# A change to a kernel

A Trainium2 kernel in raw Bass. Each change is traced through the code before it is run; then its result is given, and at the end why.

## The inputs

The reference program's inputs, by name, type and shape:

~~~text
x: float32 [8, 128, 256]
ctx_2048: float32 [8, 128, 256]
L0_xattn_wq: float32 [256, 2048]
L0_xattn_wk: float32 [256, 512]
L0_xattn_wv: float32 [256, 512]
L0_xattn_wo: float32 [2048, 256]
L0_xattn_wk_ctx: float32 [256, 512]
L0_xattn_wv_ctx: float32 [256, 512]
L0_xattn_q_norm_w: float32 [128]
L0_xattn_k_norm_w: float32 [128]
L0_ffn_gate: float32 [8, 256]
L0_ffn_expert_bias: float32 [8]
L0_ffn_w1: float32 [8, 128, 256]
L0_ffn_w2: float32 [8, 256, 128]
L0_ffn_w3: float32 [8, 128, 256]
L0_ffn_shared_w1: float32 [128, 256]
L0_ffn_shared_w2: float32 [256, 128]
L0_ffn_shared_w3: float32 [128, 256]
~~~

## The kernel

This version passes the check below. Parts that the changes do not touch are left out, as marked.

~~~python
from contextlib import ExitStack
import concourse.bass as bass
from concourse import mybir
ALU = mybir.AluOpType
ACT = mybir.ActivationFunctionType
AX_X = mybir.AxisListType.X
F32 = mybir.dt.float32
BF16 = mybir.dt.bfloat16
FP16 = mybir.dt.float16
P = 128
ROPE_THETA = 10000.0
LN_EPS = 1e-5
RMS_EPS = 1e-6
MASKED = -1e30
X_SCALE = 2.0 ** 8
W_SCALE = 2.0 ** 8
# ... lines 17 to 22 left out
XW = X_SCALE * W_SCALE
# ... lines 24 to 32 left out
def xattn_moe_kernel(nc, x, ctx, wq, wk, wv, wo, wk_ctx, wv_ctx, q_norm_w, k_norm_w,
                     gate, expert_bias, w1, w2, w3, sh_w1, sh_w2, sh_w3, cos, sin_signed, out):
    B, L, D = x.shape
    DC = D // P
# ... lines 37 to 39 left out
    E, HID, _ = w1.shape
    TOP_K = 2
    GW = R * P
    NT = 2
    TT = B // NT
    TV = TT // 2
    assert L == P and HID == P and G == 4 and DC == 2 and GW == 512
    with ExitStack() as stack:
        def sb(name, shape, dt=F32):
            return stack.enter_context(nc.sbuf_tensor(name, shape, dt))
        def sem(name):
            return stack.enter_context(nc.semaphore(name))
        x_all = sb("x_all", [P, B, D])
# ... lines 53 to 77 left out
        ident = sb("ident", [P, P])
# ... lines 79 to 87 left out
        scale_w = sb("scale_w", [P, 1])
# ... lines 89 to 110 left out
        wvc_lo = sb("wvc_lo", [P, DC, G * P], FP16)
# ... lines 112 to 126 left out
        qT_hi = sb("qT_hi", [P, GW], FP16)
        qT_lo = sb("qT_lo", [P, GW], FP16)
# ... lines 129 to 133 left out
        kT_hi = sb("kT_hi", [P, G, 2, P], FP16)
        kT_lo = sb("kT_lo", [P, G, 2, P], FP16)
        v_hi = sb("v_hi", [P, 2, G * P], FP16)
        v_lo = sb("v_lo", [P, 2, G * P], FP16)
# ... lines 138 to 142 left out
        pT_hi = sb("pT_hi", [P, 2, GW], FP16)
        pT_lo = sb("pT_lo", [P, 2, GW], FP16)
        oT_hi = sb("oT_hi", [P, G, GW], FP16)
        oT_lo = sb("oT_lo", [P, G, GW], FP16)
        w1_32 = sb("w1_32", [P, E, D])
        w3_32 = w1_32
        w1_b = sb("w1_b", [P, E, D], BF16)
        w3_b = sb("w3_b", [P, E, D], BF16)
        w2_b = sb("w2_b", [P, E, DC, HID], BF16)
# ... lines 152 to 167 stand in the diff
        key = sb("key", [P, B, E])
        ahead = sb("ahead", [P, B, E, E])
# ... lines 170 to 173 left out
        silu_s = spare[:, 0:512]
        hid_s = spare[:, 512:1024]
# ... lines 176 to 178 left out
        xb = [h.bitcast(BF16).rearrange("p (c t d) -> p c t d", c=DC, t=TT) for h in xb_homes]
# ... lines 180 to 182 left out
        hid_e = wk32[:].rearrange("p c n -> p (c n)")[:, 0:512].bitcast(BF16).rearrange("p (a t) -> p a t", a=2)
        proj = [stack.enter_context(nc.psum_tensor(f"proj{i}", [P, 512], F32)) for i in range(2)]
        turn = stack.enter_context(nc.psum_tensor("turn", [P, 512], F32))
        sc_ps = stack.enter_context(nc.psum_tensor("sc_ps", [P, R, 2 * P], F32))
        pt_ps = stack.enter_context(nc.psum_tensor("pt_ps", [P, 2, 512], F32))
        o_ps = stack.enter_context(nc.psum_tensor("o_ps", [P, 512], F32))
# ... lines 189 to 203 left out
        d_sh = sem("d_sh")
        d_out = sem("d_out")
# ... lines 206 to 286 left out
        l2_aggr = sem("l2_aggr")
        l2_var = sem("l2_var")
# ... lines 289 to 298 stand in the diff
        g_step = sem("g_step")
        sh_up = sem("sh_up")
        sh_silu = sem("sh_silu")
        sh_hid = sem("sh_hid")
# ... lines 303 to 312 left out
        y_added = sem("y_added")
        def flat(ap):
            return ap.rearrange("p a b -> p (a b)")
        sc_a, sc_b = flat(sc_ps[:, 0:2, :]), flat(sc_ps[:, 2:4, :])
# ... lines 317 to 319 left out
        shared_banks = (o_ps[:], turn[:])
        gate_ps = (proj[1][:, 0:TT * E], turn[:, 0:TT * E])
        xn2_banks = (proj[1][:], turn[:], sc_a, sc_b)
        half_e = (slice(0, E // 2), slice(E // 2, E))
# ... lines 324 to 326 left out
        def tile_of(k, t):
            n, e = k // E, k % E
            return (xb[k % NB][:, :, t, :], xn2_all[:, n * TT + t, :].rearrange("p (c d) -> p c d", c=DC),
                    weight[:, n * TT + t, e:e + 1])
        block = stack.enter_context(nc.Block())
        quarter_heads = H // 4
        own_wo = slice(2 * quarter_heads, H)
# ... lines 334 to 336 left out
        def _(sp):
            xt = x.rearrange("b l d -> l b d")
            sp.dma_start(x_all[:, 0:1, :], xt[:, 0:1, :]).then_inc(d_x0, 16)
# ... lines 340 to 347 left out
            for g in range(G):
                cols = slice(g * GW, (g + 1) * GW)
                sp.dma_start(wq32[:, :, cols], parts(wq)[:, :, cols]).then_inc(d_wq[g], 16)
                if g == 1:
                    sp.dma_start(wvc[:], parts(wv_ctx)).then_inc(d_wvc, 16)
# ... lines 353 to 360 stand in the diff
            sp.wait_ge(in_turned, 1)
            sp.dma_start(ctx_b[:], ctx[1, :, :]).then_inc(d_ctx, 16)
            sp.wait_ge(w_lo, G + 1)
            sp.dma_start(wo32, parts(wo)).then_inc(d_wo, 16)
            def turn_up(dst, src):
                for half in half_e:
                    sp.dma_start_transpose(dst[:, half].rearrange("p e c n -> p (e c) n"),
                                           src[:, half].rearrange("p e d -> p (e d)")).then_inc(d_wT, 16)
            def turn_down():
                for half in half_e:
                    sp.dma_start_transpose(w2T[:, half].rearrange("p e (c q) -> p (e c) q", c=DC),
                                           w2_b[:, half].rearrange("p e c n -> p (e c n)")).then_inc(d_wT, 16)
            for b in range(B - 1):
# ... lines 374 to 394 left out
                                 w2.rearrange("e (c p) h -> p (e c) h", p=P)).then_inc(d_w2, 16)
                    turn_up(w3T, w3_b)
# ... lines 397 to 412 stand in the diff
            def copy(out_, in_, scale=1.0):
                return nc.scalar.activation(out_, in_, ACT.Copy, scale=scale)
            act.wait_ge(c_zero, 1)
            copy(warm[:], scale_x[:])
            def split_high(src, dst):
                copy(dst, src, W_SCALE).then_inc(w_hi, 1)
            def ln_high(nb):
# ... lines 420 to 422 left out
                elif not isinstance(nb, int) or nb:
                    act.wait_ge(d_xT, 16 * (nb - 1))
                copy(x_hi, xs[:]).then_inc(ln_hi, 1)
            def in_copies(nb):
                act.wait_ge(in_turned, nb + 1)
                copy(xT[:].rearrange("p a c t -> p (a c t)"), turn[:, 0:256].bitcast(FP16)).then_inc(xT_ready, 1)
                copy(flat(cT[:]), turn[:, 256:512], CW).then_inc(cT_ready, 1)
            def ctx_high(nb):
# ... lines 431 to 433 left out
                copy(c16[:, 0], ctx_b[:], C_SCALE).then_inc(c_high, 1)
            def wc_split(i):
                src, dst = ((wkc, wkc_hi), (wvc, wvc_hi[:]))[i]
# ... lines 437 to 439 left out
                copy(dst, src[:], W_SCALE).then_inc(wc_high, 1)
            def squares(bank, dst, junk, made, count, scale, signal):
                act.wait_ge(made, count)
                for h in range(4):
                    head = slice(h * P, (h + 1) * P)
                    last = nc.scalar.activation(junk[:, head], bank[:, head], ACT.Square, scale=scale,
                                                accum_out=dst[:, h:h + 1])
                last.then_inc(signal, 1)
            def kc_squares(nb):
                seen(act, kc_mean, nb)
                squares(turn, kc_ss, kc_junk, kc_proj, nb + 1, float(P) ** -0.5, kc_sq)
            def k_squares(nb):
                seen(act, k_mean, nb)
                squares(proj[1], k_ss, k_junk, k_t12, nb + 1, float(P) ** -0.5, k_sq)
# ... lines 454 to 457 left out
            def q_copy(b, g):
                act.wait_ge(q_turned, G * b + g + 1)
                copy(qT_hi[:], turn[:], Q_SCALE / XW).then_inc(q_high, 1)
            def kc_scale(nb):
                act.wait_ge(kc_root, nb + 1)
                seen(act, kc_turned, nb)
                for g in range(G):
                    cols = slice(g * P, (g + 1) * P)
                    last = copy(kc_n[:, cols], turn[:, cols], kc_r[:, g:g + 1])
                last.then_inc(kc_norm, 1)
            def kc_copy(nb):
                act.wait_ge(kc_turned, nb + 1)
                copy(kT_hi[:, :, 0, :], turn[:].rearrange("p (g t) -> p g t", g=G), kw_scaled[:]).then_inc(kc_high, 1)
            def k_copy(nb):
                act.wait_ge(k_turned, nb + 1)
                copy(kT_hi[:, :, 1, :], proj[0][:].rearrange("p (g t) -> p g t", g=G), K_SCALE).then_inc(k_high, 1)
            def vc_copy(b):
                act.wait_ge(vc_proj, b + 1)
                seen(act, pv_done, G * b)
                copy(v_hi[:, 0, :], proj[1][:], V_SCALE / CW).then_inc(vc_high, 1)
            def v_copy(b):
                act.wait_ge(v_proj, b + 1)
                seen(act, pv_done, G * b)
                copy(v_hi[:, 1, :], turn[:], V_SCALE / XW).then_inc(v_high, 1)
            def exps(b, g, between=()):
# ... lines 483 to 485 left out
                for h in range(R):
# ... lines 487 to 489 left out
                    last = nc.scalar.activation(probs[:, h, :], sc_ps[:, h, :], ACT.Exp, bias=nbias[:, h:h + 1],
                                                scale=q_r[:, g, h:h + 1], accum_out=den[:, h:h + 1])
# ... lines 492 to 494 left out
            def p_copy(u):
                act.wait_ge(p_turned, u + 1)
                for a in range(2):
                    copy(pT_hi[:, a, :], pt_ps[:, a, :], P_SCALE).then_inc(p_high, 1)
            def o_copy(u, g):
                act.wait_ge(pv_done, u + 1)
                copy(oT_hi[:, g, :], o_ps[:], O_SCALE / (P_SCALE * V_SCALE)).then_inc(o_high, 1)
            def wo_split(i):
                act.wait_ge(*((d_wo, 16) if i < 2 else (wo_scaled, 1)))
                heads = slice(i * quarter_heads, (i + 1) * quarter_heads)
# ... lines 505 to 512 stand in the diff
            split_high(wk32[:], wk_hi[:])
            act.wait_ge(d_wq[0], 16)
# ... lines 515 to 520 left out
            copy(kw_scaled[:], kw_col[:], K_SCALE).then_inc(c_kw, 1)
# ... lines 522 to 536 left out
            def row(b, first, last):
                for g in range(G):
                    u = G * b + g
                    if ahead_of(b, g, 1, last):
                        q_copy(*ahead_of(b, g, 1, last))
                    if g == 1 and first:
                        ln_high(b + 1)
                    if g or not first:
                        p_copy(u - 1)
                    exps(b, g, (kc_copy, k_copy) if g == 3 and not last else ())
                    if g == 1 and not first and not last:
                        ln_high(b + 1)
                    if g == 2 and not last:
                        kc_squares(b + 1)
                    if ahead_of(b, g, 2, last):
                        q_squares(*ahead_of(b, g, 2, last))
                    if first and g == 3:
                        wo_split(3)
                    if g == 0:
                        v_copy(b)
                    if (g or not first) and not (g == 3 and last):
                        o_copy(u - 1, (g - 1) % G)
                    if g == 2 and not last:
                        kc_scale(b + 1)
# ... lines 561 to 567 stand in the diff
                        vc_copy(b)
                    if g == 0 and not last:
                        ctx_high(b + 1)
                    if first and g == 1:
                        wo_split(0)
                        wo_split(1)
                    if first and g == 2:
                        wo_split(2)
            row(0, True, False)
# ... lines 577 to 589 stand in the diff
                    token_turned(act, k - NB)
                dst, src, w = tile_of(k, 0)
                copy(dst, src, w).then_inc(e_scaled3, 1)
            def e_act(k):
                act.wait_ge(e_up, k + 1)
                if k >= 2:
                    act.wait_ge(e_hid, k - 1)
# ... lines 597 to 603 stand in the diff
            o_copy(G * B - 1, G - 1)
            for k in range(LEAD - 1):
                e_scale(k)
# ... lines 607 to 613 stand in the diff
            for k in range(E * NT):
                e_act(k)
                if k + LEAD < E * NT:
# ... lines 617 to 622 left out
        def _(pool):
            nc.gpsimd.memset(ident[:], 0.0)
# ... lines 625 to 628 left out
            nc.gpsimd.memset(eps_k[:], RMS_EPS * XW ** 2)
            nc.gpsimd.memset(eps_kc[:], RMS_EPS * CW ** 2)
            nc.gpsimd.memset(eps_ln[:], LN_EPS)
            nc.gpsimd.memset(scale_x[:], X_SCALE)
            nc.gpsimd.memset(scale_w[:], W_SCALE)
            nc.gpsimd.memset(power[:], -0.5).then_inc(c_zero, 1)
            pool.wait_ge(c_zero, 1)
            for m in (ident, ident16, identb):
# ... lines 637 to 650 left out
            def ln_root(nb):
# ... lines 652 to 654 left out
                nc.gpsimd.tensor_tensor(ln_rs[:], ln_r1[:], scale_x[:], ALU.mult).then_inc(ln_rstd, 1)
            def ln_low(nb):
# ... lines 657 to 661 left out
                nc.gpsimd.tensor_tensor(x_lo, xs[:], x_hi, ALU.subtract).then_inc(ln_lo, 1)
# ... lines 663 to 671 left out
            def k_scale(nb):
# ... lines 673 to 675 left out
                nc.gpsimd.tensor_tensor(k_rot[:].rearrange("p (g d) -> p g d", g=G),
                                        k_sum[:].rearrange("p (g d) -> p g d", g=G),
                                        k_r[:].unsqueeze(2).broadcast_to([P, G, P]), ALU.mult).then_inc(k_norm, 1)
# ... lines 679 to 691 left out
            for w, c, s in ((kw_sb, k_cos, k_sin), (qw_sb, q_cos, q_sin)):
                nc.gpsimd.tensor_tensor(c[:], cos_sb[:], w[:], ALU.mult)
                nc.gpsimd.tensor_tensor(s[:, 0:HW], sin_sb[:, 0:HW], w[:, HW:P], ALU.mult)
                nc.gpsimd.tensor_tensor(s[:, HW:P], sin_sb[:, HW:P], w[:, 0:HW], ALU.mult).then_inc(c_tab, 1)
# ... lines 696 to 706 left out
            def row(b, first, last, cast=None):
                for g in range(G):
                    if g == 1 and not last:
                        ln_low(b + 1)
                    if (g in (0, 3) or first) and ahead_of(b, g, 2, last):
                        q_add(*ahead_of(b, g, 2, last))
                    if g == 0 and first:
                        ln_root(b + 1)
                    if g == 2 and not last:
                        kc_roots(b + 1)
                    if ahead_of(b, g, 2, last):
                        if g in (1, 2) and not first:
                            q_add(*ahead_of(b, g, 2, last))
                        if g != 2:
                            q_roots(*ahead_of(b, g, 2, last))
                    if g == 0 and not first and not last:
                        ln_root(b + 1)
                    if g == 1 and not first:
                        l2_root(b - 1)
                    if g == 2 and not last:
                        k_roots(b + 1)
                        k_scale(b + 1)
                        q_roots(b + 1, 0)
                    if first and g == 1:
                        pool.wait_ge(d_wo, 16)
                        nc.gpsimd.tensor_tensor(wo32[:, own_wo, :], wo32[:, own_wo, :],
                                                scale_w[:].unsqueeze(2).broadcast_to([P, H // 2, D]),
                                                ALU.mult).then_inc(wo_scaled, 1)
                    if first and g == 3:
                        pool.wait_ge(wo_high, 4)
                        nc.gpsimd.tensor_tensor(wo_lo[:, own_wo, :], wo32[:, own_wo, :], wo_hi[:, own_wo, :],
                                                ALU.subtract).then_inc(wo_low2, 1)
                    if cast:
                        for i in cast_slots[g]:
                            cast(i)
            row(0, True, False)
            cast_slots = ((0,), (1,), (), (2, 3))
            quarter = E // 4
            w2_32 = w1_32[:].rearrange("p e (c h) -> p e c h", c=DC)
            def cast_to(dst, src, loaded, signal):
                def quarter_cast(i):
                    if i == 0:
                        pool.wait_ge(loaded, 16)
                    e = slice(i * quarter, (i + 1) * quarter)
                    nc.gpsimd.tensor_copy(dst[:, e], src[:, e]).then_inc(signal, 1)
                return quarter_cast
# ... lines 753 to 759 stand in the diff
                n, e = k // E, k % E
                pool.wait_ge(g_weight, n + 1)
                if k >= NB:
                    token_turned(pool, k - NB)
                tiles = slice(n * TT + TV, (n + 1) * TT)
                nc.gpsimd.tensor_tensor(xb[k % NB][:, :, TV:TT, :].rearrange("p c t d -> p t c d"),
                                        xn2_all[:, tiles, :].rearrange("p t (c d) -> p t c d", c=DC),
                                        weight[:, tiles, e:e + 1].unsqueeze(3).broadcast_to([P, TT - TV, DC, P]),
                                        ALU.mult).then_inc(e_scaled2, 1)
# ... lines 769 to 772 left out
            for k in range(3, E * NT):
                e_scale(k)
        @block.vector
        def _(dve):
            def ln_stats(nb):
                dve.wait_ge(d_x0 if isinstance(nb, int) and nb == 0 else d_x, 16)
                nc.vector.bn_stats(ln_st[:], x_all[:, nb, :]).then_inc(ln_stat, 1)
            def ln_gather(nb):
                nc.vector.bn_aggr(ln_mv[:], ln_st[:]).then_inc(ln_aggr, 1)
            def ln_scale(nb):
                dve.wait_ge(ln_rstd, nb + 1)
                seen(dve, ln_lo, nb)
                nc.vector.tensor_scalar(xs[:], x_all[:, nb, :], ln_mv[:, 0:1], ln_rs[:, 0:1],
                                        ALU.subtract, ALU.mult).then_inc(ln_xs, 1)
            def split_low(src, hi, lo, made):
                dve.wait_ge(w_hi, made)
                nc.vector.scalar_tensor_tensor(out=lo, in0=src, scalar=W_SCALE, in1=hi, op0=ALU.mult,
                                               op1=ALU.subtract).then_inc(w_lo, 1)
            def rotate(bank, t1, t2, c, s, signal):
                v = bank[:].rearrange("p (h d) -> p h d", d=P)
                halves = bank[:].rearrange("p (h s d) -> p h s d", s=2, d=P // 2)
                nc.vector.tensor_tensor(t1[:].rearrange("p (h d) -> p h d", d=P), v,
                                        c[:].unsqueeze(1).broadcast_to([P, 4, P]), ALU.mult)
                nc.vector.tensor_tensor(
                    t2[:].rearrange("p (h s d) -> p h s d", s=2, d=P // 2), halves[:, :, ::-1, :],
                    s[:].rearrange("p (s d) -> p s d", s=2).unsqueeze(1).broadcast_to([P, 4, 2, P // 2]),
                    ALU.mult).then_inc(signal, 1)
            def low(lo, src, scale, hi):
                return nc.vector.scalar_tensor_tensor(out=lo, in0=src, scalar=scale, in1=hi, op0=ALU.mult,
                                                      op1=ALU.subtract)
            def ctx_low(nb):
                dve.wait_ge(c_high, nb)
                low(c16[:, 1], ctx_b[:], C_SCALE, c16[:, 0]).then_inc(c_low16, 1)
            def wc_split(i):
                src, hi, lo = ((wkc, wkc_hi, wkc_lo), (wvc, wvc_hi[:], wvc_lo[:]))[i]
                dve.wait_ge(wc_high, i + 1)
                low(lo, src[:], W_SCALE, hi).then_inc(wc_low, 1)
# ... lines 810 to 817 left out
            def q_low(b, g):
                dve.wait_ge(q_high, G * b + g + 1)
                low(qT_lo[:], turn[:], Q_SCALE / XW, qT_hi[:]).then_inc(q_ready, 1)
            def vc_low(b):
                dve.wait_ge(vc_high, b + 1)
                low(v_lo[:, 0, :], proj[1][:], V_SCALE / CW, v_hi[:, 0, :]).then_inc(vc_ready, 1)
            def v_low(b):
                dve.wait_ge(v_high, b + 1)
                low(v_lo[:, 1, :], turn[:], V_SCALE / XW, v_hi[:, 1, :]).then_inc(v_ready, 1)
            def o_low(u, g):
                dve.wait_ge(o_high, u + 1)
                low(oT_lo[:, g, :], o_ps[:], O_SCALE / (P_SCALE * V_SCALE), oT_hi[:, g, :]).then_inc(o_ready, 1)
            def wo_split(i):
                dve.wait_ge(wo_high, i + 1)
                heads = slice(i * quarter_heads, (i + 1) * quarter_heads)
                low(wo_lo[:, heads, :], wo32[:, heads, :], W_SCALE, wo_hi[:, heads, :]).then_inc(wo_low, 1)
# ... lines 834 to 841 left out
            def q_turn(b, g):
# ... lines 843 to 845 left out
                rotate(proj[g % 2], q_t1, q_t2, q_cos, q_sin, q_t12)
            def scores_max(b, g):
# ... lines 848 to 853 left out
                nc.vector.tensor_tensor(nbias[:], nmax[:], q_r[:, g, :], ALU.mult).then_inc(s_bias, 1)
            def normalise(b, g):
# ... lines 856 to 859 left out
                for h in range(R):
                    last = nc.vector.tensor_scalar(probs[:, h, :], probs[:, h, :], rden[:, h:h + 1], None, ALU.mult)
                last.then_inc(s_probs, 1)
            def p_low(u):
                for a in range(2):
                    dve.wait_ge(p_high, 2 * u + 1 + a)
                    low(pT_lo[:, a, :], pt_ps[:, a, :], P_SCALE, pT_hi[:, a, :]).then_inc(p_ready, 1)
            def residual(b):
                dve.wait_ge(wo_done, b + 1)
                nc.vector.scalar_tensor_tensor(out=x_all[:, b, :], in0=proj[0][:, 0:D],
                                               scalar=1.0 / (O_SCALE * W_SCALE), in1=x_all[:, b, :], op0=ALU.mult, op1=ALU.add).then_inc(x1_ready, 1)
                dve.wait_ge(d_x, 16)
                dve.wait_ge(x1_ready, b + 1)
                nc.vector.bn_stats(ln2_st[:], x_all[:, b, :]).then_inc(l2_stat, 1)
# ... lines 874 to 876 left out
            def second_norm(b):
                dve.wait_ge(l2_rstd, b + 1)
                nc.vector.tensor_scalar(xn2_all[:, b, :], x_all[:, b, :], ln2_mv[:, 0:1], ln2_rs[:, 0:1],
# ... lines 880 to 887 stand in the diff
            ln_scale(0)
            split_low(wk32[:], wk_hi[:], wk_lo[:], 1)
# ... lines 890 to 904 left out
            def row(b, first, last):
                for g in range(G):
                    u = G * b + g
# ... lines 908 to 913 stand in the diff
                        split_low(wv32[:], wv_hi[:], wv_lo[:], G + 2)
                    if ahead_of(b, g, 1, last):
                        q_low(*ahead_of(b, g, 1, last))
                    if g == 1 and not first and not last:
                        ln_scale(b + 1)
                    if g or not first:
                        p_low(u - 1)
                    if g == 2 and not first:
# ... lines 922 to 924 left out
                    if g == 0 and not last:
                        ln_stats(b + 1)
# ... lines 927 to 932 stand in the diff
                    normalise(b, g)
                    if g == 3 and first:
# ... lines 935 to 939 left out
                    if g == 1 and not first:
                        residual(b - 1)
                    if g == 1 and first:
# ... lines 943 to 949 stand in the diff
                    if g == 0:
                        vc_low(b)
                    if g == 0 and not last:
                        ctx_low(b + 1)
            row(0, True, False)
            with dve.Fori(1, B - 1) as b:
                row(b, False, False)
            row(B - 1, False, True)
# ... lines 958 to 962 left out
            def router(n, part):
                ts = slice(n * TT, (n + 1) * TT)
                if part == 0:
                    dve.wait_ge(g_exp, n + 1)
                    then_wait(nc.vector.tensor_scalar(r_den[:, ts], r_exp[:, ts], 1.0, None, ALU.add))
                    then_wait(nc.vector.reciprocal(score[:, ts], r_den[:, ts]))
                    then_wait(nc.vector.tensor_tensor(key[:, ts], score[:, ts],
                                                      bias_sb[:].unsqueeze(1).broadcast_to([P, TT, E]), ALU.add))
                if part == 1:
                    rival = key[:, ts].unsqueeze(2).broadcast_to([P, TT, E, E])
                    own = key[:, ts].unsqueeze(3).broadcast_to([P, TT, E, E])
                    nc.vector.tensor_tensor(tied[:, ts], rival, own, ALU.is_equal)
                    then_wait(nc.vector.tensor_tensor(ahead[:, ts], rival, own, ALU.is_gt))
                if part == 2:
                    then_wait(nc.vector.tensor_tensor(tied[:, ts], tied[:, ts],
                                                      lower[:].unsqueeze(1).broadcast_to([P, TT, E, E]), ALU.mult))
                    then_wait(nc.vector.tensor_tensor(ahead[:, ts], ahead[:, ts], tied[:, ts], ALU.add))
                if part == 3:
                    then_wait(nc.vector.tensor_reduce(rank[:, ts], ahead[:, ts], AX_X, ALU.add))
                    nc.vector.scalar_tensor_tensor(out=weight[:, ts], in0=rank[:, ts], scalar=TOP_K - 0.5,
                                                   in1=score[:, ts], op0=ALU.is_lt,
                                                   op1=ALU.mult).then_inc(g_weight, 1)
            def e_scale(k):
# ... lines 986 to 988 left out
                dst, src, w = tile_of(k, 1)
                nc.vector.tensor_scalar(dst, src, w, None, ALU.mult).then_inc(e_scaled, 1)
            def e_hidden(k):
                dve.wait_ge(e_silu, k + 1)
                seen(dve, e_down, k - 1 - (k - 1) // E)
                nc.vector.tensor_tensor(hid_e[:, k % 2, :], up_banks(k)[1], silu_e[:, k % 2, :],
                                        ALU.mult).then_inc(e_hid, 1)
            dve.wait_ge(c_low, 1)
            dve.wait_ge(d_sh, 80)
# ... lines 998 to 1002 left out
            o_low(G * B - 1, G - 1)
            e_scale(0)
# ... lines 1005 to 1016 stand in the diff
                    rows = slice(n * TT + 2 * i, n * TT + 2 * i + 2)
                    nc.vector.tensor_tensor(x_all[:, rows, :], proj[i][:].rearrange("p (t d) -> p t d", d=D),
# ... lines 1019 to 1024 stand in the diff
                    router(1, 0)
# ... lines 1026 to 1029 left out
                if k + LEAD < E * NT:
# ... lines 1031 to 1034 left out
        def _(pe):
            def project(bank, hi, lo, cols, signal):
                n = 0
                for a, w in ((0, hi), (0, lo), (1, hi)):
                    for c in range(DC):
                        last = nc.tensor.matmul(bank[:], xT[:, a, c, :], w[:, c, cols], start=(n == 0),
                                                stop=(n == 3 * DC - 1))
                        n += 1
                last.then_inc(signal, 1)
            def project_ctx(b, bank, w, hi, lo, signal):
# ... lines 1045 to 1048 left out
                for i, (a, w) in enumerate(terms):
                    for c in range(DC):
                        last = nc.tensor.matmul(bank[:], a[:, c, :], w[:, c, :], start=(i == 0 and c == 0),
                                                stop=(i == len(terms) - 1 and c == DC - 1))
                last.then_inc(signal, 1)
            def turn_inputs():
# ... lines 1055 to 1057 left out
                x16 = turn[:, 0:256].bitcast(FP16)
                for a, src in enumerate((x_hi, x_lo)):
                    for c in range(DC):
                        nc.tensor.transpose(x16[:, (a * DC + c) * P:(a * DC + c + 1) * P],
                                            src[:, c * P:(c + 1) * P], ident16[:])
                for c in range(DC):
                    last = nc.tensor.transpose(turn[:, 256 + c * P:256 + (c + 1) * P], ctx_b[:, c * P:(c + 1) * P],
                                               ident[:])
# ... lines 1066 to 1134 left out
            def scores(b, g):
                u = G * b + g
                def product(a, w, h, start):
                    nc.tensor.matmul(sc_ps[:, h, :], a[:, h * P:(h + 1) * P],
                                     w[:, g, :, :].rearrange("p a t -> p (a t)"),
                                     start=start, stop=False, skip_group_check=True)
# ... lines 1141 to 1156 left out
                for h in range(R):
                    product(qT_hi, kT_lo, h, False)
                    last = nc.tensor.matmul(sc_ps[:, h, P:2 * P], identb[:], causal[:], start=False,
                                            stop=(h % 2 == 1), skip_group_check=True)
                last.then_inc(s_done, 1)
            def turn_probs(b, g):
# ... lines 1163 to 1165 left out
                for a in range(2):
                    for h in range(R):
                        last = nc.tensor.transpose(pt_ps[:, a, h * P:(h + 1) * P], probs[:, h, a * P:(a + 1) * P],
                                                   ident[:])
                last.then_inc(p_turned, 1)
            def mix(u, g):
                seen(pe, o_ready, u)
                for a in range(2):
                    pe.wait_ge(p_ready, 2 * u + 1 + a)
                    for i, (v, p) in enumerate(((v_hi, pT_hi), (v_lo, pT_hi), (v_hi, pT_lo))):
# ... lines 1176 to 1178 left out
            def out_quarter(g):
                if g == 0:
# ... lines 1181 to 1186 stand in the diff
                        last = nc.tensor.matmul(proj[0][:, 0:D], o[:, g, (h % R) * P:(h % R + 1) * P], w[:, h, :],
                                                start=(h == 0 and i == 0), stop=(h == H - 1 and i == 2))
                if g == G - 1:
                    last.then_inc(wo_done, 1)
            def out_proj(b):
# ... lines 1192 to 1195 left out
                for h in range(H):
                    if h == H - R:
                        pe.wait_ge(o_ready, G * b + G)
                    for i, (o, w) in enumerate(((oT_hi, wo_hi), (oT_hi, wo_lo), (oT_lo, wo_hi))):
                        last = nc.tensor.matmul(proj[0][:, 0:D], o[:, h // R, (h % R) * P:(h % R + 1) * P],
                                                w[:, h, :], start=(h == 0 and i == 0), stop=(h == H - 1 and i == 2))
                last.then_inc(wo_done, 1)
            def turn_down_gate():
                pe.wait_ge(d_sh, 80)
                pe.wait_ge(x1_ready, B - 1)
                for c in range(DC):
                    nc.tensor.transpose(proj[0][:, c * P:(c + 1) * P], sh2[:, c, :], ident[:])
                for c in range(DC):
# ... lines 1209 to 1220 stand in the diff
                for c in range(DC):
                    for t in range(2):
                        last = nc.tensor.transpose(xn2_banks[i][:, (2 * c + t) * P:(2 * c + t + 1) * P],
                                                   xn2_all[:, 2 * i + t, c * P:(c + 1) * P], ident[:])
                last.then_inc(n_turned[i], 1)
# ... lines 1226 to 1236 stand in the diff
                    nc.tensor.matmul(o_ps[:, 0:P], identb[:], causal[:], start=True, stop=True)
            pe.wait_ge(c_ready, 1)
# ... lines 1239 to 1256 left out
            def row(b, first, last):
                for g in range(G):
                    u = G * b + g
                    scores(b, g)
                    if ahead_of(b, g, 1, last):
                        q_turn(*ahead_of(b, g, 1, last), last)
                    if g or not first:
                        turn_probs(b, g)
                    if first and g < 2:
                        pe.wait_ge(w_lo, g + 4)
                    if ahead_of(b, g, 2, last):
                        q(*ahead_of(b, g, 2, last))
                    if g == 3 and not last:
                        kc_turn(b + 1)
                        k_turn(b + 1)
                    if g == 2 and not last:
                        kc(b + 1)
                        k(b + 1)
                    if g == 0:
                        vc(b)
                        if not first:
                            mix(u - 1, G - 1)
                        else:
                            pe.wait_ge(w_lo, G + 2)
                        v(b)
                    if g == 1:
                        if not first:
                            out_proj(b - 1)
                        pe.wait_ge(vc_ready, b + 1)
                        pe.wait_ge(v_ready, b + 1)
                    if g == 2 and last:
                        turn_down_gate()
# ... lines 1289 to 1297 stand in the diff
            with pe.Fori(1, B - 1) as b:
                row(b, False, False)
# ... lines 1300 to 1306 stand in the diff
            out_quarter(2)
            out_quarter(3)
            def expert_up(k):
# ... lines 1310 to 1312 left out
                if k < 2:
                    pe.wait_ge(n_ready[2 + k], 1)
                for bank, w in zip(up_banks(k), (w1T, w3T)):
                    for c in range(DC):
                        last = nc.tensor.matmul(bank, w[:, k % E, c, :], xbT[k % NX][:, c, :], start=(c == 0),
                                                stop=(c == DC - 1))
                last.then_inc(e_up, 1)
# ... lines 1320 to 1327 stand in the diff
                if k % E < E - 1:
                    last.then_inc(e_down, 1)
            def shared_up(n):
# ... lines 1331 to 1339 stand in the diff
                    pe.wait_ge(x1_ready, B)
# ... lines 1341 to 1351 stand in the diff
            expert_up(0)
            turn_xn2(3, (s_exp, U))
            shared_down(0)
# ... lines 1355 to 1361 left out
            for k in range(2, E - 1):
                expert_down(k)
# ... lines 1364 to 1371 stand in the diff
_INS = ['x', 'ctx_2048', 'L0_xattn_wq', 'L0_xattn_wk', 'L0_xattn_wv', 'L0_xattn_wo', 'L0_xattn_wk_ctx',
        'L0_xattn_wv_ctx', 'L0_xattn_q_norm_w', 'L0_xattn_k_norm_w', 'L0_ffn_gate', 'L0_ffn_expert_bias',
        'L0_ffn_w1', 'L0_ffn_w2', 'L0_ffn_w3', 'L0_ffn_shared_w1', 'L0_ffn_shared_w2', 'L0_ffn_shared_w3']
def rotary_tables(tokens, width):
# ... lines 1376 to 1378 left out
    freqs = np.outer(np.arange(tokens, dtype=f32), inv).astype(f32)
# ... lines 1380 to 1400 left out
~~~

## The check

Each version is built for the chip and then run in the instruction-level simulator with its race detector on. The run must end, and the outputs must be finite and agree with the reference within bounds. A version can fail by a data race, a semaphore race, a deadlock, NaN or inf, wrong values, a read of memory that it has not written, or a refusal by the build. The simulator fills memory that was never written with NaN and refuses most reads of bytes that still belong to an earlier tile.

## Change 1, to the kernel above

~~~diff
--- before.py
+++ after.py
@@ -152,16 +152,18 @@
         w1T = sb("w1T", [P, E, DC, HID], BF16)
         w3T = sb("w3T", [P, E, DC, HID], BF16)
         w2T = sb("w2T", [P, E, D], BF16)
-        sh1 = sb("sh1", [P, D])
-        sh3 = sb("sh3", [P, D])
+        sh13 = sb("sh13", [P, 2, D])
+        sh13_h = sb("sh13_h", [P, 2, 2, D], FP16)
         sh2 = sb("sh2", [P, DC, HID])
-        sh13T = sb("sh13T", [P, 2, DC, HID])
+        sh13T = sb("sh13T", [P, 2, 2, DC, HID], FP16)
         sh2T = sb("sh2T", [P, D])
         gate_sb = sb("gate_sb", [E, D])
-        gateT = sb("gateT", [P, DC, E])
+        gate_hi = sb("gate_hi", [P, DC, E], FP16)
+        gate_lo = sb("gate_lo", [P, DC, E], FP16)
         bias_sb = sb("bias_sb", [P, E])
         lower = sb("lower", [P, E, E])
-        xn2T = sb("xn2T", [P, DC, B * P])
+        xn2T_hi = sb("xn2T_hi", [P, DC, B * P], FP16)
+        xn2T_lo = sb("xn2T_lo", [P, DC, B * P], FP16)
         r_exp = sb("r_exp", [P, B, E])
         r_den = sb("r_den", [P, B, E])
         score = sb("score", [P, B, E])
@@ -289,10 +291,15 @@
         l2_rstd = sem("l2_rstd")
         l2_done = sem("l2_done")
         t_sh2 = sem("t_sh2")
-        t_sh13 = sem("t_sh13")
         r_sh2 = sem("r_sh2")
-        r_sh13 = sem("r_sh13")
+        gate_high = sem("gate_high")
+        gate_ready = sem("gate_ready")
+        sh_scaled = sem("sh_scaled")
+        sh_high = sem("sh_high")
+        sh_low = sem("sh_low")
+        d_shT = sem("d_shT")
         n_turned = [sem(f"n_turned{i}") for i in range(B // 2)]
+        n_high = [sem(f"n_high{i}") for i in range(B // 2)]
         n_ready = [sem(f"n_ready{i}") for i in range(B // 2)]
         g_logit = sem("g_logit")
         g_exp = sem("g_exp")
@@ -353,8 +360,8 @@
                     sp.dma_start(wv32[:], parts(wv)).then_inc(d_wv, 16)
             sp.dma_start(x_all[:, 1:B, :], xt[:, 1:B, :]).then_inc(d_x, 16)
             sp.dma_start(w1_32[:], w1.rearrange("e h d -> h e d")).then_inc(d_w1, 16)
-            sp.dma_start(sh1[:], sh_w1).then_inc(d_sh, 16)
-            sp.dma_start(sh3[:], sh_w3).then_inc(d_sh, 16)
+            sp.dma_start(sh13[:, 0], sh_w1).then_inc(d_sh, 16)
+            sp.dma_start(sh13[:, 1], sh_w3).then_inc(d_sh, 16)
             sp.dma_start(sh2[:], parts(sh_w2)).then_inc(d_sh, 16)
             sp.dma_start(gate_sb[:], gate).then_inc(d_sh, 16)
             sp.dma_start(bias_sb[:], expert_bias.partition_broadcast(P)).then_inc(d_sh, 16)
@@ -397,16 +404,21 @@
                 if b == 3:
                     sp.wait_ge(w2_cast, 4)
                     turn_down()
+                if b == 4:
+                    sp.wait_ge(sh_high, 1)
+                    sp.wait_ge(sh_low, 1)
+                    sp.dma_start_transpose(sh13T[:].rearrange("p s a c h -> p (s a c) h"),
+                                           sh13_h[:].rearrange("p s a d -> p (s a d)")).then_inc(d_shT, 16)
             for k in range(E * NT):
                 for scaled in (e_scaled, e_scaled2, e_scaled3):
                     sp.wait_ge(scaled, k + 1)
                 seen(sp, e_up, k - NX + 1)
                 sp.dma_start_transpose(xbT[k % NX].rearrange("p c (t n) -> p (c t) n", t=TT),
                                        xb[k % NB].rearrange("p c t d -> p (c t d)")).then_inc(d_xbT[k % NX], 16)
-            with sp.Fori(0, B // 2) as i:
+            for i in range(B // 2):
                 sp.wait_ge(y_added, i + 1)
-                sp.dma_start(out.rearrange("b l d -> l b d")[:, bass.ds(i * 2, 2), :],
-                             x_all[:, bass.ds(i * 2, 2), :]).then_inc(d_out, 16)
+                sp.dma_start(out.rearrange("b l d -> l b d")[:, 2 * i:2 * i + 2, :],
+                             x_all[:, 2 * i:2 * i + 2, :]).then_inc(d_out, 16)
             sp.wait_ge(d_out, 16 * (B // 2))
         @block.scalar
         def _(act):
@@ -505,8 +517,8 @@
                 copy(wo_hi[:, heads, :], wo32[:, heads, :], W_SCALE if i < 2 else 1.0).then_inc(wo_high, 1)
             def xn_copy(i):
                 act.wait_ge(n_turned[i], 1)
-                copy(xn2T[:, :, i * 2 * P:(i + 1) * 2 * P],
-                     xn2_banks[i].rearrange("p (c t) -> p c t", c=DC)).then_inc(n_ready[i], 1)
+                copy(xn2T_hi[:, :, i * 2 * P:(i + 1) * 2 * P],
+                     xn2_banks[i].rearrange("p (c t) -> p c t", c=DC), X_SCALE).then_inc(n_high[i], 1)
             ln_high(0)
             in_copies(0)
             act.wait_ge(d_wk, 16)
@@ -561,7 +573,7 @@
                         k_squares(b + 1)
                     if g == 2 and last:
                         act.wait_ge(t_sh2, 1)
-                        copy(gateT[:].rearrange("p c e -> p (c e)"), proj[0][:, D:D + DC * E])
+                        copy(flat(gate_hi[:]), proj[0][:, D:D + DC * E], W_SCALE).then_inc(gate_high, 1)
                         copy(sh2T[:], proj[0][:, 0:D]).then_inc(r_sh2, 1)
                         xn_copy(1)
                     if g == 0:
@@ -577,13 +589,10 @@
             with act.Fori(1, B - 1) as b:
                 row(b, False, False)
             row(B - 1, False, True)
-            def turned(dst, bank, made, signal, blocks="p e c n -> p (e c n)"):
-                act.wait_ge(made, 1)
-                copy(dst.rearrange(blocks), bank).then_inc(signal, 1)
             def gate_exp(n):
                 act.wait_ge(g_logit, n + 1)
                 nc.scalar.activation(flat(r_exp[:, n * TT:(n + 1) * TT, :]), gate_ps[n], ACT.Exp,
-                                     scale=-1.0).then_inc(g_exp, 1)
+                                     scale=-1.0 / XW).then_inc(g_exp, 1)
             def e_scale(k):
                 act.wait_ge(g_weight, k // E + 1)
                 if k >= NB:
@@ -597,7 +606,6 @@
                 nc.scalar.activation(silu_e[:, k % 2, :], up_banks(k)[0], ACT.Silu).then_inc(e_silu, 1)
             o_copy(G * B - 2, G - 2)
             gate_exp(0)
-            turned(sh13T[:], turn[:], t_sh13, r_sh13, "p a c n -> p (a c n)")
             xn_copy(2)
             p_copy(G * B - 1)
             nc.scalar.activation(warm[:], scale_x[:], ACT.Silu)
@@ -607,7 +615,7 @@
             def shared_silu(n):
                 act.wait_ge(sh_up, n + 1)
                 seen(act, sh_hid, n)
-                nc.scalar.activation(silu_s, shared_banks[0], ACT.Silu).then_inc(sh_silu, 1)
+                nc.scalar.activation(silu_s, shared_banks[0], ACT.Silu, scale=1.0 / XW).then_inc(sh_silu, 1)
             shared_silu(0)
             xn_copy(3)
             e_scale(LEAD - 1)
@@ -753,7 +761,21 @@
             row(1, False, False, cast_to(w1_b, w1_32, d_w1, w1_cast))
             row(2, False, False, cast_to(w3_b, w1_32, d_w3, w3_cast))
             row(3, False, False, cast_to(w2_b, w2_32, d_w2, w2_cast))
-            with pool.Fori(4, B - 1) as b:
+            def shared_split(i):
+                if i == 0:
+                    pool.wait_ge(d_sh, 80)
+                    nc.gpsimd.tensor_tensor(flat(sh13[:]), flat(sh13[:]), scale_w[:].broadcast_to([P, 2 * D]),
+                                            ALU.mult).then_inc(sh_scaled, 1)
+                if i == 1:
+                    pool.wait_ge(sh_scaled, 1)
+                    nc.gpsimd.tensor_copy(sh13_h[:, 0], sh13[:]).then_inc(sh_high, 1)
+                if i == 2:
+                    pool.wait_ge(sh_high, 1)
+                    nc.gpsimd.tensor_tensor(sh13_h[:, 1], sh13[:], sh13_h[:, 0],
+                                            ALU.subtract).then_inc(sh_low, 1)
+            cast_slots = ((0,), (1,), (), (2,))
+            row(4, False, False, shared_split)
+            with pool.Fori(5, B - 1) as b:
                 row(b, False, False)
             row(B - 1, False, True)
             def e_scale(k):
@@ -880,8 +902,17 @@
                                         ALU.subtract, ALU.mult).then_inc(l2_done, 1)
             def xn_copy(i):
                 dve.wait_ge(n_turned[i], 1)
-                nc.vector.tensor_copy(xn2T[:, :, i * 2 * P:(i + 1) * 2 * P],
-                                      xn2_banks[i].rearrange("p (c t) -> p c t", c=DC)).then_inc(n_ready[i], 1)
+                nc.vector.tensor_scalar(xn2T_hi[:, :, i * 2 * P:(i + 1) * 2 * P],
+                                        xn2_banks[i].rearrange("p (c t) -> p c t", c=DC), X_SCALE, None,
+                                        ALU.mult).then_inc(n_high[i], 1)
+            def xn_low(i):
+                dve.wait_ge(n_high[i], 1)
+                tokens = slice(i * 2 * P, (i + 1) * 2 * P)
+                low(xn2T_lo[:, :, tokens], xn2_banks[i].rearrange("p (c t) -> p c t", c=DC), X_SCALE,
+                    xn2T_hi[:, :, tokens]).then_inc(n_ready[i], 1)
+            def gate_split():
+                dve.wait_ge(gate_high, 1)
+                low(flat(gate_lo[:]), proj[0][:, D:D + DC * E], W_SCALE, flat(gate_hi[:])).then_inc(gate_ready, 1)
             ln_stats(0)
             dve.wait_ge(ln_stat, 1)
             ln_gather(0)
@@ -908,6 +939,9 @@
                     if g == 1 and first:
                         ln_scale(b + 1)
                     scores_max(b, g)
+                    if g == 3 and last:
+                        xn_low(1)
+                        o_low(u - 2, 1)
                     if g == 3 and first:
                         wo_split(0)
                     if first and g == 0:
@@ -927,6 +961,7 @@
                         dve.wait_ge(ln_stat, b + 2)
                     if g == 2 and last:
                         xn_copy(0)
+                        xn_low(0)
                     if g == 3 and not last:
                         kc_low(b + 1)
                         k_low(b + 1)
@@ -943,7 +978,9 @@
                         wc_split(1)
                     if g == 0:
                         v_low(b)
-                    if g or not first:
+                    if g == 2 and last:
+                        gate_split()
+                    elif g or not first:
                         o_low(u - 1, (g - 1) % G)
                     if g == 2 and not last:
                         k_add(b + 1)
@@ -1005,12 +1042,14 @@
             e_scale(1)
             residual(B - 1)
             e_scale(2)
+            xn_low(2)
             second_norm(B - 1)
             e_scale(3)
             def shared_hidden(n):
                 dve.wait_ge(sh_silu, n + 1)
                 seen(dve, e_down, n)
-                nc.vector.tensor_tensor(hid_s, shared_banks[1], silu_s, ALU.mult).then_inc(sh_hid, 1)
+                nc.vector.scalar_tensor_tensor(out=hid_s, in0=shared_banks[1], scalar=1.0 / XW, in1=silu_s,
+                                               op0=ALU.mult, op1=ALU.mult).then_inc(sh_hid, 1)
             def add_out(n):
                 for i in range(2):
                     dve.wait_ge(y_down, 2 * n + i + 1)
@@ -1019,6 +1058,7 @@
                                             x_all[:, rows, :], ALU.add).then_inc(y_added, 1)
             shared_hidden(0)
             e_scale(LEAD - 1)
+            xn_low(3)
             for k in range(E * NT):
                 e_hidden(k)
                 if k == 1:
@@ -1181,6 +1221,7 @@
                     pe.wait_ge(wo_low2, 1)
                     pe.wait_ge(wo_low, 2)
                     pe.wait_ge(r_sh2, 1)
+                    pe.wait_ge(gate_ready, 1)
                 pe.wait_ge(o_ready, G * (B - 1) + g + 1)
                 for h in range(g * R, (g + 1) * R):
                     for i, (o, w) in enumerate(((oT_hi, wo_hi), (oT_hi, wo_lo), (oT_lo, wo_hi))):
@@ -1209,12 +1250,6 @@
                     last = nc.tensor.transpose(proj[0][:, D + c * E:D + (c + 1) * E], gate_sb[:, c * P:(c + 1) * P],
                                                ident[0:E, 0:E])
                 last.then_inc(t_sh2, 1)
-            def turn_shared():
-                for a, src in enumerate((sh1, sh3)):
-                    for c in range(DC):
-                        last = nc.tensor.transpose(turn[:, (a * DC + c) * P:(a * DC + c + 1) * P],
-                                                   src[:, c * P:(c + 1) * P], ident[:])
-                last.then_inc(t_sh13, 1)
             def turn_xn2(i, free):
                 pe.wait_ge(*free)
                 pe.wait_ge(l2_done, 2 * i + 2)
@@ -1226,11 +1261,13 @@
             def logits(n):
                 for i in (2 * n, 2 * n + 1):
                     pe.wait_ge(n_ready[i], 1)
+                pe.wait_ge(gate_ready, 1)
                 for t in range(TT):
-                    for c in range(DC):
-                        last = nc.tensor.matmul(gate_ps[n][:, t * E:(t + 1) * E],
-                                                xn2T[:, c, (n * TT + t) * P:(n * TT + t + 1) * P],
-                                                gateT[:, c, :], start=(c == 0), stop=(c == DC - 1))
+                    tokens = slice((n * TT + t) * P, (n * TT + t + 1) * P)
+                    for i, (a, w) in enumerate(((xn2T_hi, gate_hi), (xn2T_hi, gate_lo), (xn2T_lo, gate_hi))):
+                        for c in range(DC):
+                            last = nc.tensor.matmul(gate_ps[n][:, t * E:(t + 1) * E], a[:, c, tokens], w[:, c, :],
+                                                    start=(i == 0 and c == 0), stop=(i == 2 and c == DC - 1))
                 last.then_inc(g_logit, 1)
             def keep_warm(count):
                 for _ in range(count):
@@ -1289,9 +1326,8 @@
                         turn_xn2(0, (q_sq, G * B))
                         turn_xn2(1, (q_ready, G * B))
                     if g == 3 and last:
-                        pe.wait_ge(r_sh2, 1)
+                        out_quarter(0)
                         logits(0)
-                        turn_shared()
                     if g:
                         mix(u - 1, g - 1)
             row(0, True, False)
@@ -1300,7 +1336,6 @@
             row(B - 1, False, True)
             U = G * B
             turn_xn2(2, (s_exp, U))
-            out_quarter(0)
             turn_probs(B, 0)
             out_quarter(1)
             mix(U - 1, G - 1)
@@ -1320,8 +1355,11 @@
             def expert_down(k):
                 pe.wait_ge(e_hid, k + 1)
                 for t in range(TT):
+                    if k == E and t % 2 == 0:
+                        pe.wait_ge(y_added, t // 2 + 1)
                     last = nc.tensor.matmul(proj[t // 2][:, (t % 2) * D:(t % 2 + 1) * D],
-                                            hid_e[:, k % 2, t * P:(t + 1) * P], w2T[:, k % E, :], start=False,
+                                            hid_e[:, k % 2, t * P:(t + 1) * P], w2T[:, k % E, :],
+                                            start=(k == E and t % 2 == 0),
                                             stop=(k % E == E - 1 and t % 2 == 1), skip_group_check=True)
                     if k % E == E - 1 and t % 2 == 1:
                         last.then_inc(y_down, 1)
@@ -1331,9 +1369,11 @@
                 for a, bank in enumerate(shared_banks):
                     if n and a:
                         pe.wait_ge(g_exp, 2)
-                    for c in range(DC):
-                        last = nc.tensor.matmul(bank, sh13T[:, a, c, :], xn2T[:, c, n * TT * P:(n + 1) * TT * P],
-                                                start=(c == 0), stop=(c == DC - 1))
+                    tokens = slice(n * TT * P, (n + 1) * TT * P)
+                    for i, (w, x2) in enumerate(((0, xn2T_hi), (1, xn2T_hi), (0, xn2T_lo))):
+                        for c in range(DC):
+                            last = nc.tensor.matmul(bank, sh13T[:, w, a, c, :], x2[:, c, tokens],
+                                                    start=(i == 0 and c == 0), stop=(i == 2 and c == DC - 1))
                 last.then_inc(sh_up, 1)
             def shared_down(n):
                 if n == 0:
@@ -1341,11 +1381,9 @@
                     pe.wait_ge(g_exp, 1)
                 pe.wait_ge(sh_hid, n + 1)
                 for t in range(TT):
-                    if n and t % 2 == 0:
-                        pe.wait_ge(y_added, t // 2 + 1)
                     nc.tensor.matmul(proj[t // 2][:, (t % 2) * D:(t % 2 + 1) * D], hid_s[:, t * P:(t + 1) * P],
-                                     sh2T[:], start=(t % 2 == 0), stop=False, skip_group_check=True)
-            pe.wait_ge(r_sh13, 1)
+                                     sh2T[:], start=(n == 0 and t % 2 == 0), stop=False, skip_group_check=True)
+            pe.wait_ge(d_shT, 16)
             shared_up(0)
             pe.wait_ge(p_ready, 2 * U)
             pe.wait_ge(d_wT, wT_landed)
@@ -1364,8 +1402,9 @@
                 expert_up(k + 2)
             expert_down(E - 1)
             expert_up(E + 1)
-            shared_down(1)
             for k in range(E, E * NT):
+                if k == E * NT - 1:
+                    shared_down(1)
                 expert_down(k)
                 if k + 2 < E * NT:
                     expert_up(k + 2)
~~~

### Trace

1. Hunks in order.
- Buffers: `sh1`/`sh3` become `sh13` and `sh13_h` (FP16). `sh13T`, `gateT` and `xn2T` become FP16 high/low forms.
- Semaphores: `t_sh13` and `r_sh13` go. `gate_high`, `gate_ready`, `sh_scaled`, `sh_high`, `sh_low`, `d_shT` and four `n_high` come.
- SP: loads into `sh13`, a DMA transpose at `b == 4`, and the output loop unrolled.
- ACT: `xn_copy` writes `xn2T_hi`, the gate copy signals `gate_high`, `turned` goes, and `1/XW` scales come.
- Pool: `shared_split` in row 4; `Fori` starts at 5.
- DVE: `xn_low`, `gate_split`, a moved `o_low`, and a scaled `shared_hidden`.
- PE: `out_quarter(0)` moves into the last row, `turn_shared` goes, three-term logits and shared up come, and `shared_down(1)` moves behind `expert_down(E*NT-2)`.

2. Sizes. Four `xn2_banks`, one per pair of rows, give B = 8, TT = 4 and D = 256. `sh1` + `sh3` were 2048 bytes per partition and `sh13` is 2048. `sh13T` stays 2*2*2*128*2 = 2048, `xn2T_hi` + `xn2T_lo` stay 8192, and the gate is equal. Only `sh13_h` adds 2048. The growth is small. Semaphores grow by 8; the list spans about 124 lines.

3. Shared weights. Is `d_sh` still 80? Five DMAs of 16 give 80. Pool row 4 uses `cast_slots = ((0,), (1,), (), (2,))`, read by `row` when it is called. Call 0 scales and increments `sh_scaled`; call 1 waits for it, writes `sh13_h[:, 0]` and increments `sh_high`; call 2 waits for that and writes `sh13_h[:, 1]`. Each instruction stays on its own partitions as well. The DMA waits for both. It moves 1024 FP16 columns in 8 blocks of 128 into `p (s a c) h`, which matches `sh13T[:, w, a, c, :]`. It is issued from SP like the other transposes, so it is one stream. `pe.wait_ge(d_shT, 16)` stands before `shared_up(0)`.

4. Can the SP wait at `b == 4` starve a row? It needs Pool row 4, g = 3. The printed `b == 3` case waits for `w2_cast` 4 from Pool row 3, g = 3, so the lag is equal and only one iteration later. Lines 374 to 394, the rest of that loop, are left out; nothing printed closes a cycle.

5. Arithmetic. `xn2T` carries X_SCALE, the gate and shared weights W_SCALE, so the products carry XW. `gate_exp` uses `-1.0 / XW`, the silu `1.0 / XW`, and the hidden product scales its up bank by `1.0 / XW`. High*high, high*low and low*high are present in both products. Engine inputs from PSUM number one per DVE instruction and all new outputs lie in SBUF, so the operands are legal.

6. Do the `xn2` banks survive until `xn_low`? Bank 0 (`proj[1]`): `xn_copy(0)`, then `xn_low(0)` behind `n_high[0]`. Bank 1 (`turn`): ACT copy, then DVE in g = 3 behind `n_high[1]`. The next PE writers are `logits(0)`, which waits for `n_ready[0]` and `n_ready[1]`, and `shared_up(0)` after it. Banks 2 and 3: `expert_up(0)` waits for `n_ready[2]` and `expert_up(1)` for `n_ready[3]`. Both increments now come from `xn_low`, so they cover the second read.

7. Last row, progress. At g = 2 DVE reaches `gate_split()`, waiting for ACT's gate copy, which needs `t_sh2`. PE issues `turn_down_gate()` and both `turn_xn2` before `mix(u - 1, 1)`. That mix needs `o_ready` u-1, supplied by the `o_low` of g = 1. At g = 3 DVE does `scores_max`, `xn_low(1)` and `o_low(u - 2, 1)`. PE's `out_quarter(0)` needs `o_ready` G*(B-1)+1 = 29, already there. `mix(30, 2)` needs `o_ready` 30, which that moved `o_low` gives. No cycle.

8. After the rows. DVE `xn_low(2)` follows `residual(B - 1)`, which needs `out_quarter(3)`; PE issues that before `expert_up(0)`. `turn_xn2(3)` needs `l2_done` 8 from `second_norm(B - 1)`, which follows `xn_low(2)` without needing PE. `xn_low(3)` follows `shared_hidden(0)`, and ACT copies bank 3 after `shared_silu(0)`. Closed.

9. Accumulation of the second half. `expert_down(E)` starts `proj[0]` at t = 0 and `proj[1]` at t = 2, each behind `y_added` 1 or 2. At t = 1 and 3 the bits are clear, so the matmul overwrites, as the Trainium skill's PSUM page states. `shared_down(1)` then adds with no start, and the final `expert_down` stops and signals `y_down`. `hid_s` is written by `shared_hidden(1)` before `sh_hid` 2, for which PE waits.

10. `proj[0]` around the gate. After `turn_down_gate` ACT runs `copy(flat(gate_hi[:]), proj[0][:, D:D + DC * E], W_SCALE).then_inc(gate_high, 1)` and next `copy(sh2T[:], proj[0][:, 0:D]).then_inc(r_sh2, 1)`. DVE runs `dve.wait_ge(gate_high, 1)` and then `low(..., proj[0][:, D:D + DC * E], ...)`. Does anything order the DVE read against ACT's second read? `gate_high` fires at the end of the first copy, before the second ends. `gate_split` does not wait for `r_sh2`, and ACT does not wait for `gate_ready`. Only PE waits for both, in `out_quarter(0)`. The `sh2T` copy and `gate_split` are therefore unordered.

11. Does it matter, since both only read and the columns differ? `proj[0]` is [P, 512] F32, exactly one 2 KiB bank, and both reads span all 128 partitions. The Trainium skill's PSUM page says that a ScalarE read together with a VectorE read of one bank and quadrant collides, disjoint columns included. The other printed pairs of these engines stay apart: `k_squares` waits for `k_t12`, the end of the DVE reads, `v_low` waits for the only ACT copy of its bank, and `p_copy` signals once per bank. Before the change DVE read nothing from the gate columns, so this overlap is new.

12. Weighing. The shared transposes, the high/low products, the moved `o_low` and the moved `shared_down(1)` all close. The one open pair is ACT's `sh2T` copy against DVE's `gate_split` on the bank of `proj[0]`. It is unordered on every schedule; whether the reads meet in time depends on when DVE arrives, and whether the detector counts two reads is not shown. The forecast is a PSUM bank conflict there, with a pass as the alternative if only writes count.

Verdict before the run: it fails with a data race (chance of passing: 46 in 100).

### Result

The version failed with a data race.

~~~text
PsumBankConflict: PSUM bank conflict (core 0): DVE READ(proj0) and the earlier Activation READ(proj0) both use PSUM bank 0, partitions 0-31, and nothing orders them: the earlier instruction is Activation instruction #535 and engine DVE is only synchronized with Activation instructions through #534.
Prior Instruction I-617 : ACT Activation out=[dt.float32@sh2T_set:[[256, 128], [1, 256]]] in=[dt.float32@proj0_set:[[512, 128], [1, 256]], 0, 1, 0] func=ActivationFunctionType.Copy  update:S[r_sh2]++1
Current Instruction I-1754 : DVE TensorScalarPtr wait:S[gate_high]>=1 out=[dt.float16@gate_lo_set:[[16, 128], [1, 16]]] in=[dt.float32@proj0_set+256:[[512, 128], [1, 16]], 256, dt.float16@gate_hi_set:[[16, 128], [1, 16]]] op0=AluOpType.mult reverse0=False op1=AluOpType.subtract reverse1=False apply_transpose=False is_tensor_scalar_addr=False is_scalar_tensor_tensor=True is_tensor_tensor_scan=False negate_second_output=False  update:S[gate_ready]++1
~~~

## Trying a fix

Steps 10 and 11 found it: Activation #535 (I-617) is the `sh2T` copy, DVE I-1754 is the `low` of `gate_split`, and `gate_high` covers Activation only through #534. The repair puts the DVE read behind `r_sh2`, which the `sh2T` copy raises.

~~~diff
--- before.py
+++ after.py
@@ -913,4 +913,5 @@
             def gate_split():
                 dve.wait_ge(gate_high, 1)
+                dve.wait_ge(r_sh2, 1)
                 low(flat(gate_lo[:]), proj[0][:, D:D + DC * E], W_SCALE, flat(gate_hi[:])).then_inc(gate_ready, 1)
             ln_stats(0)
~~~

With `r_sh2` at 1 both ACT reads of `proj[0]` have ended before `gate_split` reads that bank. ACT waits for nothing between its two copies, so the added wait closes no cycle, and it adds no semaphore or space. The remaining risk is a second fault later in the last row or the tail, around the moved `out_quarter(0)`, the new `xn_low` calls or the moved `shared_down(1)`, which the stop at the first conflict hid. A pass is more likely. Chance of passing: 77 in 100.

The patched version passed the check.

The pass confirms that the `r_sh2` wait orders DVE's read of `proj[0]` after both ACT reads and that no further fault showed; the patched version was not run on a chip. The patch cures the fault and keeps all of change 1. It gives up only the overlap of `gate_split` with the `sh2T` copy. The first conflict hid no second one, so the risk that the forecast named did not come about.

## Why change 1 failed

The deciding rule, in the message and on the Trainium skill's PSUM page alike, is that two engines need an order per bank and quadrant, even when both only read. Before the change ACT alone read what `turn_down_gate` had written in this bank, and PE waited for `r_sh2` before it wrote there again.

A chip would be harmed when the reads overlap: the page measured ScalarE-read with VectorE-read, disjoint columns included, as `PSUM_COLLISION` with mostly wrong data. This kernel on a chip: not run.

The trace in hindsight. The forecast was right, at a chance of passing of 46 in 100. Steps 10 and 11 decided it and hold. The result settles the doubt in step 12, "whether the detector counts two reads": it does, with nothing else needed than the missing order. Step 4 rested partly on left-out lines of the SP loop. The patched version keeps the transposes, `xn_low`, the moved `o_low` and the moved `shared_down(1)` as they were, and its pass agrees with steps 3 and 6 to 9.

To carry over. When a change gives one engine a new PSUM access behind another engine's semaphore, list every access, read or write, of that bank and quadrant that the other engine issues after the increment too, since even two reads at different columns need an order.
